# A change to a kernel

A Trainium2 kernel in raw Bass. Each change is traced through the code before it is run; then its result is given, and at the end why.

## The inputs

From the reference program:

~~~python
kernel_name = 'mk_adaln_ffn_d1_seqx_r2_4e7306'
~~~

The reference program's inputs, by name, type and shape:

~~~text
x: float32 [16, 512, 1024]
cond_1024: float32 [16, 512]
L0_cond_W3: float32 [512, 1024]
L0_cond_b3: float32 [1024]
L0_cond_W2: float32 [1024, 1024]
L0_cond_b2: float32 [1024]
L0_ffn_W_base: float32 [1024, 1024]
L0_ffn_b_base: float32 [1024]
L0_ffn_A_s: float32 [1024, 16]
L0_ffn_B_s: float32 [16, 1024]
L0_ffn_A_r: float32 [6, 1024, 16]
L0_ffn_B_r: float32 [6, 16, 1024]
L0_ffn_W_router: float32 [1024, 6]
L0_ffn_b_router: float32 [6]
~~~

## The kernel

This version passes the check below. Parts that the changes do not touch are left out, as marked.

~~~python
from contextlib import ExitStack
import concourse.bass as bass
from concourse import mybir
F32 = mybir.dt.float32
F32R = mybir.dt.float32r
ALU = mybir.AluOpType
ACT = mybir.ActivationFunctionType
AX = mybir.AxisListType
P = 128
NPROD = 7
H = 4
G11, G22, G12, G21 = range(4)
ONTO = (2, 3, 4, 6)
BATCH_OF = {G11: 0, G21: 0, G12: 1, G22: 1}
HALF_OF = {G11: 0, G21: 1, G12: 0, G22: 1}
C11, C12, C22, C21 = range(4)
GB, GA = range(2)
Q11, Q12, Q21, Q22 = range(4)
def adaln_ffn(nc, xT, condT, w3, w2, b2, wbase, bbase, acat, bcat, brouter, outT, E, R):
    NB, K, _, T = xT.shape
    NP = NB // 2
    D = K * P
    QK = w3.shape[1]
    AC = P
    assert E + (E + 1) * R <= AC
    TT = T // P
    HALF = K // 2
# ... lines 28 to 30 left out
    y_dram = nc.dram_tensor("y_scratch", (NB, K, P, T), F32, kind="Internal").ap()
    hw_dram = nc.dram_tensor("hw_scratch", (NB, AC, T), F32, kind="Internal").ap()
    logits_dram = nc.dram_tensor("logits_scratch", (NB, E, T), F32, kind="Internal").ap()
    gates_dram = nc.dram_tensor("gates_scratch", (NB, E, T), F32, kind="Internal").ap()
    with ExitStack() as ctx:
        def sb(name, shape, dt=F32, stack=ctx):
            return stack.enter_context(nc.sbuf_tensor(name, shape, dt))
        def sem(name):
            return ctx.enter_context(nc.semaphore(name))
        act_hi = sb("act_hi", [P, 2 * H, T], F32R)
        act_lo = sb("act_lo", [P, 2 * H, T], F32R)
        src = sb("src", [P, 4 * H, T])
# ... lines 43 to 45 left out
        buf3_lo = sb("buf3_lo", [P, H, T], F32R, rounded)
        rounded.close()
        buf1 = sb("buf1", [P, H, T])
        buf2 = sb("buf2", [P, H, T])
        buf3 = sb("buf3", [P, H, T])
        early = ExitStack()
        sb("early_pad0", [P, 3 * H, T], F32, early)
        w3_raw = sb("w3_raw", [P, 2, QK, D // 2], F32, early)
# ... lines 54 to 60 stand in the diff
        b3_sb = cond_b3[:, QK * NB:QK * NB + K]
        early.close()
        early = ExitStack()
        sb("early_pad2", [P, 4 * H, T], F32, early)
        s2 = sb("s2", [P, H, T], F32, early)
        sb("early_pad3", [P, (NPROD - 5) * H, T], F32, early)
        sb("early_pad4", [P, 4 * H, T], F32, early)
        s12 = sb("s12", [P, H, T], F32, early)
        r21 = sb("r21", [P, H, T], F32, early)
        r22 = sb("r22", [P, H, T], F32, early)
        early.close()
        early = ExitStack()
        wh_raw = sb("wh_raw", [P, NPROD, H, T], F32, early)
        wl_raw = sb("wl_raw", [P, NPROD, H, T], F32, early)
        early.close()
        w_hi = sb("w_hi", [P, NPROD, H, T], F32R)
        w_lo = sb("w_lo", [P, NPROD, H, T], F32R)
        stage1 = ExitStack()
        yhi = sb("yhi", [P, 2, T], F32R, stage1)
        a_hi = sb("a_hi", [P, K * AC], F32R, stage1)
        a_lo = sb("a_lo", [P, K * AC], F32R, stage1)
        h_sb = [sb("h_b", [AC, T], F32, stage1)]
        beats = sb("beats", [P, TT, E, E], F32, stage1)
# ... lines 84 to 96 stand in the diff
        earlier = sb("earlier", [P, E, E], F32, stage1)
        logits = sb("logits", [P, E, TT], F32, stage1)
        ex = sb("ex", [P, E, TT], F32, stage1)
        wtok = sb("wtok", [P, E, TT], F32, stage1)
        rank = sb("rank", [P, TT, E], F32, stage1)
        lmax = sb("lmax", [P, TT], F32, stage1)
        den = sb("den", [P, TT], F32, stage1)
        bb_sb = sb("bb_sb", [P, K], F32, stage1)
        stage1.close()
        stage1 = ExitStack()
        a_raw = sb("a_raw", [P, K * AC], F32, stage1)
        stage1.close()
        stage2 = ExitStack()
        sb("pad5", [P, D], F32, stage2)
        low_raw = sb("low_raw", [AC, D], F32, stage2)
# ... lines 112 to 114 left out
        stage2.close()
        low_hi = sb("low_hi", [AC, D], F32R)
        low_lo = sb("low_lo", [AC, D], F32R)
        ha_hi = sb("ha_hi", [AC, T], F32R)
        ha_lo = sb("ha_lo", [AC, T], F32R)
        hb_lo = sb("hb_lo", [AC, T], F32R)
        hb_hi = sb("hb_hi", [AC, T], F32R)
        hd = sb("hd", [AC, T])
# ... lines 123 to 138 stand in the diff
        w2_hi_done = sem("w2_hi_done")
        s4_hi_done = sem("s4_hi_done")
        s3_hi_done = sem("s3_hi_done")
        a22_hi_done = sem("a22_hi_done")
        w2_lo_done = sem("w2_lo_done")
        s2_hi_done = sem("s2_hi_done")
        s1_hi_done = sem("s1_hi_done")
        s1_made = sem("s1_made")
        s2_made = sem("s2_made")
        s4_made = sem("s4_made")
        s3_made = sem("s3_made")
# ... lines 150 to 158 stand in the diff
        t1_made = sem("t1_made")
        t2_made = sem("t2_made")
        t3_made = sem("t3_made")
        t4_made = sem("t4_made")
        hi_done = sem("hi_done")
        lo_done = sem("lo_done")
        op_used = sem("op_used")
        bank_done = sem("bank_done")
# ... lines 167 to 217 left out
        last_half_stored = sem("last_half_stored")
        def slot(g, n, k):
            return H * ((g + n) % 2) + k
        def op_no(g, n, k):
            return OPS * g + H * n + k + 1
        def used_no(g, n, k):
            return (H - 1) * (NPROD * g + n) + k + 1
        def group_no(g, n, j):
# ... lines 226 to 233 stand in the diff
            return 2 * i + w + 1
        def loads(g, q, n=0):
            if g < NP:
                return 16 * (g + 1)
            return 16 * (NP + {G11: 1, G21: 1, G12: 3, G22: 2}[q] * (g - NP) + n + 1)
        tile = lambda q, k: H * q + k
        STEPS = 10
        WB_ORDER = (0, 1, 3, 2, 4, 5, 6)
# ... lines 242 to 244 left out
        def _(sp):
            def load_x(i, q, k):
                sp.dma_start(src[:, tile(q, k), :], xT[2 * i + BATCH_OF[q], H * HALF_OF[q] + k]
                             ).then_inc(x_loaded[tile(q, k)], 16)
            def load_y(p, q, k):
                if q == G11:
# ... lines 251 to 257 left out
                sp.dma_start(src[:, tile(q, k), :], y_dram[2 * p + BATCH_OF[q], H * HALF_OF[q] + k]
                             ).then_inc(x_loaded[tile(q, k)], 16)
            def load_next(i, q, k):
                if i < LAST:
                    load_x(i + 1, q, k)
                else:
                    load_y(0, q, k)
            def load_w3(h, k):
                sp.dma_start(w3_raw[:, h, k], w3[h, k]).then_inc(w3_loaded[h * QK + k], 16)
            def load_w2(q, raw, k):
                sp.dma_start(raw[:, k, :], w2[q // 2, H * (q % 2) + k]).then_inc(w2_loaded[H * min(q, Q21) + k], 16)
            def load_quadrant(out, q, done):
                first = K * (q // 2) + H * (q % 2)
                sp.dma_start(out, wbase[first:first + H].rearrange("k p w -> p k w")).then_inc(done, 16)
            def store_logits(i, w):
                sp.wait_ge(h_copied, gate_no(i, w))
                sp.dma_start(logits_dram[2 * i + (w == GB)], h_sb[w][0:E, :]).then_inc(logits_stored, 16)
# ... lines 275 to 285 left out
            def load_grow(i, w):
# ... lines 287 to 289 left out
                    sp.wait_ge(hw_ready, n - 1)
                else:
                    sp.wait_ge(grow_set, 2)
                for e in range(E):
                    sp.dma_start(grow[E + e * R:E + (e + 1) * R, :],
                                 gates_dram[2 * i + (w == GB), e].partition_broadcast(R)).then_inc(grow_loaded, 16)
            def store_hw(i, w):
                sp.wait_ge(hw_ready, gate_no(i, w))
# ... lines 298 to 309 stand in the diff
            for k in range(H):
                load_x(0, G12, k)
            for k in range(H):
                load_x(0, G22, k)
            for k in range(H):
                load_w2(Q21, r21, k)
                load_w2(Q22, r22, k)
            sp.dma_start(b2_sb[:], b2).then_inc(bias_loaded, 16)
# ... lines 318 to 323 left out
            def pair(i):
# ... lines 325 to 328 left out
                if last:
                    sp.wait_ge(bank_done, group_no(i, 0, H - 1))
                    load_quadrant(wl_raw[:, 0], Q11, wl_loaded[0])
# ... lines 332 to 360 left out
                for k in range(H):
                    sp.wait_ge(lo_done, op_no(i, 5, k))
                    load_next(i, G11, k)
# ... lines 364 to 370 left out
                if last:
                    sp.wait_ge(wb_s1, H)
                    load_quadrant(wh_raw[:, 2], Q11, wh_loaded[2])
                    load_quadrant(wl_raw[:, 4], Q12, wl_loaded[4])
                for k in range(H):
                    sp.wait_ge(lo_done, op_no(i, 6, k))
                    load_next(i, G21, k)
# ... lines 378 to 385 left out
                sp.dma_start(y_dram[2 * i + 1, K - 1], buf3[:, H - 1, :]).then_inc(buf3_stored[H - 1], 16)
                if i == 0:
                    load_next(0, G12, H - 1)
                if last:
                    sp.wait_ge(bank_done, group_no(i, 5, H - 1))
                    load_quadrant(wl_raw[:, 5], Q11, wl_loaded[5])
# ... lines 392 to 417 left out
            def pair2(p):
# ... lines 419 to 434 left out
                for k in range(H):
                    sp.wait_ge(lo_done, op_no(g, 3, k))
                    sp.dma_start(src[:, tile(G12, k), :], xT[2 * p, k]).then_inc(x_loaded[tile(G12, k)], 16)
# ... lines 438 to 443 left out
                for k in range(H):
                    sp.wait_ge(lo_done, op_no(g, 4, k))
                    sp.dma_start(src[:, tile(G22, k), :], xT[2 * p, H + k]).then_inc(x_loaded[tile(G22, k)], 16)
                for j in range(H):
                    sp.wait_ge(c11_out, four(p, j))
                    sp.dma_start(outT[2 * p, j], buf1[:, j, :]).then_inc(buf1_stored[j], 16)
                    sp.dma_start(src[:, tile(G12, j), :], xT[2 * p + 1, H + j]).then_inc(x_loaded[tile(G12, j)], 16)
                for j in range(H):
                    sp.wait_ge(buf1_stored[j], 16 * (2 * g + 1))
                    sp.dma_start(buf1[:, j, :], xT[2 * p + 1, j]).then_inc(x12_loaded[j], 16)
                if p == 0:
                    store_gates(LAST, GA)
                if more:
                    for k in range(H):
                        sp.wait_ge(lo_done, op_no(g, 5, k))
                        load_y(p + 1, G11, k)
# ... lines 460 to 467 left out
                if more:
# ... lines 469 to 471 left out
                    for k in range(H):
                        sp.wait_ge(lo_done, op_no(g, 6, k))
                        load_y(p + 1, G21, k)
# ... lines 475 to 483 left out
                pair2(p)
            sp.wait_ge(c21_done, four(ALL - 1, H - 1))
            sp.dma_start(outT[2 * LAST, K - 1, :, 0:T // 2], buf2[:, H - 1, 0:T // 2]).then_inc(buf2_stored[H - 1], 16)
            sp.wait_ge(last_half_stored, 16)
            for j in range(H):
                sp.wait_ge(buf1_stored[j], 16 * 2 * ALL)
                sp.wait_ge(buf2_stored[j], 16 * ALL)
# ... lines 491 to 504 stand in the diff
                for k in ks:
# ... lines 506 to 512 stand in the diff
            def shift2_of(i, ks=range(H)):
                k = ks[-1]
                pool.wait_ge(shift_made[G22], four(i, k))
                pool.wait_ge(shift_made[G12], four(i, k))
                nc.gpsimd.tensor_tensor(shift2[:, ks[0]:k + 1], shift[:, H * G22 + ks[0]:H * G22 + k + 1],
                                        shift[:, H * G12 + ks[0]:H * G12 + k + 1], ALU.subtract
                                        ).then_inc(shift2_made, len(ks))
            def w2_high(n, raw, k):
                nc.gpsimd.tensor_copy(w_hi[:, n, k, :], raw[:, k, :]).then_inc(w2_hi_done, 1)
            for k in range(H):
                pool.wait_ge(w2_loaded[H * Q12 + k], 16)
                w2_high(1, r12, k)
            for k in range(H):
                shift_of(0, G21, (k,))
# ... lines 527 to 531 left out
            for i in range(1, NP):
                shift_of(i, G22)
                shift_of(i, G11)
                shift_of(i, G12)
                shift2_of(i)
                shift_of(i, G21)
        @block.scalar
        def _(act):
            def x_scale(i, q, k):
                t = tile(q, k)
# ... lines 542 to 547 stand in the diff
            def free(g, n, k):
                if k < H - 1:
                    act.wait_ge(op_used, used_no(g, n, k) - 2 * (H - 1))
                else:
                    act.wait_ge(bank_done, group_no(g, n, H - 1) - 2 * H)
            def high(g, n, k, first=False):
                func, source, shifted = ACT.Copy, src, False
                if n == 2:
                    source, t = buf3, k
                else:
                    q = {0: G11, 1: G21, 3: G12, 4: G22, 5: G11, 6: G21}[n]
# ... lines 559 to 570 left out
                else:
                    act.wait_ge(x_loaded[t], loads(g, q))
                    func = ACT.Copy if n == 0 else ACT.Relu
                if not first:
                    free(g, n, k)
                if shifted:
                    nc.scalar.activation(act_hi[:, slot(g, n, k), :], source[:, t, :], ACT.Identity,
                                         bias=shift[:, t:t + 1]).then_inc(hi_done, 1)
                else:
                    nc.scalar.activation(act_hi[:, slot(g, n, k), :], source[:, t, :], func).then_inc(hi_done, 1)
            def y_high(i, c, j):
                func = ACT.Copy
# ... lines 583 to 598 left out
            def copy_p0(g, j):
# ... lines 600 to 604 left out
                nc.scalar.activation(buf1[:, j, :], ps[:, j, :], ACT.Copy).then_inc(p0_copied, 1)
            def copy_u2(g, j):
# ... lines 607 to 611 left out
                nc.scalar.activation(buf2[:, j, :], ps[:, j, :], ACT.Copy).then_inc(u2_copied, 1)
            def copy_u4(g, j):
                act.wait_ge(bank_done, group_no(g, 3, j))
                if g == 0:
                    nc.scalar.activation(src[:, tile(G12, j), :], ps[:, j, :], ACT.Copy).then_inc(u4_copied, 1)
# ... lines 617 to 620 left out
                nc.scalar.activation(buf3[:, j, :], ps[:, j, :], ACT.Copy).then_inc(u4_copied, 1)
# ... lines 622 to 624 left out
            def c12(i, j):
# ... lines 626 to 628 left out
                nc.scalar.activation(buf1[:, j, :], ps[:, j, :], ACT.Relu, bias=b2_sb[:, j:j + 1]
                                     ).then_inc(c12_done, 1)
            def copy_h(i, w):
                act.wait_ge(y_used, y_no(i, C22 if w == GB else C21, H - 1))
                if i > 0:
                    act.wait_ge(hw_stored[w], 16 * i)
                nc.scalar.activation(h_sb[w][:], ps[0:AC, H_BANK[w], :], ACT.Copy).then_inc(h_copied, 1)
            def exponent(i, w):
# ... lines 637 to 675 stand in the diff
            high(0, 1, H - 1, True)
            for k in range(H):
                x_scale(0, G22, k)
            for j in range(H):
                copy_p0(0, j)
            def sum_high(n, raw, k):
                act.wait_ge(s2_made if n == 2 else s1_made, k + 1)
                nc.scalar.activation(w_hi[:, n, k, :], raw[:, k, :], ACT.Copy
# ... lines 684 to 691 left out
            nc.scalar.activation(a_hi[:], a_raw[:], ACT.Copy).then_inc(a_hi_made, 1)
            act.wait_ge(bias_loaded, 16 * 3)
            def wb_high(n, k):
# ... lines 695 to 705 left out
                nc.scalar.activation(w_hi[:, n, k, :], wl_raw[:, 2 if n == 3 else n, k, :], ACT.Copy
                                     ).then_inc(wb_hi_done, 1)
            def s3_high(k):
                act.wait_ge(s3_made, k + 1)
                nc.scalar.activation(w_hi[:, 5, k, :], r21[:, k, :], ACT.Copy).then_inc(s3_hi_done, 1)
            def pair(i):
# ... lines 712 to 722 left out
                if i == 0:
# ... lines 724 to 727 left out
                    for k in range(H):
                        act.wait_ge(s4_made, k + 1)
                        act.wait_ge(w2_lo_done, 2 * H + k + 1)
                        nc.scalar.activation(w_hi[:, 4, k, :], r12[:, k, :], ACT.Copy).then_inc(s4_hi_done, 1)
# ... lines 732 to 752 left out
                    for k in range(H):
                        act.wait_ge(w2_lo_done, 4 * H + k + 1)
                        nc.scalar.activation(w_hi[:, 6, k, :], r22[:, k, :], ACT.Copy).then_inc(a22_hi_done, 1)
# ... lines 756 to 758 left out
                    for k in range(H):
                        x_scale(1, G22, k)
                    y_high(0, C12, 3)
                    y_high(0, C22, 0)
                    for k in range(H):
                        x_scale(1, G11, k)
# ... lines 765 to 771 left out
                    for k in range(H):
                        x_scale(1, G21, k)
                else:
# ... lines 775 to 801 left out
                    for j in range(H):
# ... lines 803 to 807 left out
                        if not last:
                            x_scale(i + 1, G22, j)
# ... lines 810 to 812 left out
                    for j in range(H):
# ... lines 814 to 816 left out
                        if not last:
                            x_scale(i + 1, G11, j)
# ... lines 819 to 821 left out
                    for j in range(H):
# ... lines 823 to 825 left out
                        if not last:
                            x_scale(i + 1, G21, j)
# ... lines 828 to 831 left out
            def lr_high_a(p):
# ... lines 833 to 835 left out
                nc.scalar.activation(ha_hi[:], ha_raw[:], ACT.Copy).then_inc(lr_hi_done, 1)
            def lr_high_b(p):
# ... lines 838 to 842 left out
                nc.scalar.activation(hb_hi[:], hb_raw[:], ACT.Copy).then_inc(lr_hi_done, 1)
            def lr_high_d(p):
                act.wait_ge(hd_made, p + 1)
                act.wait_ge(lr_done, four(p, H - 1))
                nc.scalar.activation(ha_hi[:], hd[:], ACT.Copy).then_inc(lr_hi_done, 1)
            def pair2(p):
# ... lines 849 to 866 left out
                if p == 0:
                    exponent(LAST, GB)
                    act.wait_ge(low_loaded, 16)
                    nc.scalar.activation(low_hi[:], low_raw[:], ACT.Copy).then_inc(low_hi_done, 1)
# ... lines 871 to 896 left out
                        lr_high_d(p)
                if p < LAST:
                    for j in range(H):
                        high(g + 1, 0, j)
            for p in range(NP):
                pair2(p)
            act.wait_ge(c21_done, four(ALL - 1, H - 1) + 1)
            act.dma_start(outT[2 * LAST, K - 1, :, T // 2:T], buf2[:, H - 1, T // 2:T]).then_inc(last_half_stored, 16)
# ... lines 905 to 918 stand in the diff
                                        ALU.subtract).then_inc(w2_lo_done, 1)
            def w2_low(n, raw, ks=range(H)):
                for k in ks:
                    if n == 4:
                        dve.wait_ge(s4_hi_done, k + 1)
                    elif n == 5:
                        dve.wait_ge(s3_hi_done, k + 1)
                    elif n == 6:
# ... lines 927 to 933 left out
            def low(g, n, k):
                s = slot(g, n, k)
                if n == 2:
                    source = buf3[:, k, :]
                else:
                    t = tile({0: G11, 1: G21, 3: G12, 4: G22, 5: G11, 6: G21}[n], k)
                    source = src[:, t, :]
                dve.wait_ge(hi_done, op_no(g, n, k))
                if g < NP and n in (0, 1, 3, 4):
                    nc.vector.scalar_tensor_tensor(act_lo[:, s, :], source, shift[:, t:t + 1],
                                                   act_hi[:, s, :].bitcast(F32), ALU.add,
                                                   ALU.subtract).then_inc(lo_done, 1)
                elif g >= NP and n in (1, 4):
                    nc.vector.scalar_tensor_tensor(act_lo[:, s, :], source, 0.0, act_hi[:, s, :].bitcast(F32),
                                                   ALU.max, ALU.subtract).then_inc(lo_done, 1)
                else:
                    nc.vector.tensor_tensor(act_lo[:, s, :], source, act_hi[:, s, :].bitcast(F32),
                                            ALU.subtract).then_inc(lo_done, 1)
            def t1(g, k):
# ... lines 953 to 960 stand in the diff
                else:
                    dve.wait_ge(x_loaded[t], loads(g, G12))
                    dve.wait_ge(x_loaded[a], loads(g, G11))
                    nc.vector.tensor_tensor(src[:, t, :], src[:, t, :], src[:, a, :], ALU.subtract
                                            ).then_inc(t1_made, 1)
            def t2(g, k):
                dve.wait_ge(t1_made, four(g, k))
# ... lines 968 to 971 left out
                if g < NP:
                    dve.wait_ge(shift2_made, four(g, k))
                    nc.vector.scalar_tensor_tensor(buf3[:, k, :], src[:, tile(G22, k), :], shift2[:, k:k + 1],
                                                   src[:, tile(G12, k), :], ALU.add, ALU.subtract
                                                   ).then_inc(t2_made, 1)
                else:
                    dve.wait_ge(x_loaded[tile(G22, k)], loads(g, G22))
                    nc.vector.scalar_tensor_tensor(buf3[:, k, :], src[:, tile(G22, k), :], 0.0,
                                                   src[:, tile(G12, k), :], ALU.max, ALU.subtract).then_inc(t2_made, 1)
            def t3(g, k):
                t = tile(G11, k)
                dve.wait_ge(t2_made, four(g, k))
                if g < NP:
                    nc.vector.scalar_tensor_tensor(src[:, t, :], buf3[:, k, :], shift[:, t:t + 1], src[:, t, :],
                                                   ALU.subtract, ALU.subtract).then_inc(t3_made, 1)
                else:
                    nc.vector.tensor_tensor(src[:, t, :], buf3[:, k, :], src[:, t, :], ALU.subtract
                                            ).then_inc(t3_made, 1)
            def t4(g, k):
                dve.wait_ge(lo_done, op_no(g, 1, k))
                if g < NP:
                    t = tile(G21, k)
                    nc.vector.scalar_tensor_tensor(src[:, t, :], src[:, t, :], shift[:, t:t + 1], buf3[:, k, :],
                                                   ALU.add, ALU.subtract).then_inc(t4_made, 1)
                else:
                    nc.vector.scalar_tensor_tensor(src[:, tile(G21, k), :], src[:, tile(G21, k), :], 0.0,
                                                   buf3[:, k, :], ALU.max, ALU.subtract).then_inc(t4_made, 1)
            def add_bank(bank, bias, buf, done):
                nc.vector.scalar_tensor_tensor(buf, ps[:, bank, :], bias, buf, ALU.add, ALU.add).then_inc(done, 1)
            def c11(g, j):
                dve.wait_ge(p0_copied, four(g, j))
                dve.wait_ge(bank_done, group_no(g, 1, j))
                bias = b2_sb if g < NP else bb_sb
                add_bank(Z_BANK + (j % 2 if g > 0 else j), bias[:, j:j + 1], buf1[:, j, :], c11_done)
            def c22(g, j):
                dve.wait_ge(u4_copied, four(g, j))
                dve.wait_ge(bank_done, group_no(g, 5, j))
                bias = b2_sb if g < NP else bb_sb
                if g == 0:
                    dve.wait_ge(t4_made, j + 1)
                    nc.vector.scalar_tensor_tensor(buf3[:, j, :], ps[:, j, :], bias[:, H + j:H + j + 1],
                                                   src[:, tile(G12, j), :], ALU.add, ALU.add).then_inc(c22_done, 1)
                else:
                    add_bank(j, bias[:, H + j:H + j + 1], buf3[:, j, :], c22_done)
            def c21(g, j):
                dve.wait_ge(u2_copied, four(g, j))
                dve.wait_ge(bank_done, group_no(g, 6, j))
                bias = b2_sb if g < NP else bb_sb
                add_bank(j, bias[:, H + j:H + j + 1], buf2[:, j, :], c21_done)
# ... lines 1021 to 1038 left out
            over_experts = [P, TT, E]
            pairs = [P, TT, E, E]
            by_token = lambda v: v[:].rearrange("p e t -> p t e")
            def gate_logits(i, w):
# ... lines 1043 to 1045 left out
                nc.vector.tensor_tensor(tok, tok, br_sb[:, :].unsqueeze(1).to_broadcast(over_experts),
                                        ALU.add).then_inc(gate_step, 1)
# ... lines 1048 to 1052 left out
            def gate_weights(i, w):
# ... lines 1054 to 1063 left out
                then_next(nc.vector.tensor_tensor(gates, gates, den[:, :].unsqueeze(2).to_broadcast(over_experts),
                                                  ALU.mult))
# ... lines 1066 to 1069 left out
                then_next(nc.vector.tensor_tensor(
                    ties[:], ties[:], earlier[:, :, :].unsqueeze(1).to_broadcast(pairs), ALU.mult))
                then_next(nc.vector.tensor_tensor(beats[:], beats[:], ties[:], ALU.add))
                then_next(nc.vector.reduce_sum(rank[:], beats[:], axis=AX.X))
                if n > 1:
                    dve.wait_ge(gates_stored, 16 * (n - 1))
                nc.vector.scalar_tensor_tensor(by_token(wtok), rank[:], 1.5, gates, ALU.is_lt, ALU.mult
                                               ).then_inc(gates_ready, 1)
                assert step[0] == STEPS
            def gate_apply(i, w):
                n = gate_no(i, w)
                h = h_sb[w]
# ... lines 1082 to 1111 stand in the diff
                    low(0, 1, k - 1)
            t1(0, 0)
            low(0, 1, H - 1)
            for k in range(1, H):
                t1(0, k)
            def sums(k):
                dve.wait_ge(w2_loaded[H * Q21 + k], 32)
                nc.vector.tensor_tensor(s12[:, k, :], r21[:, k, :], r22[:, k, :], ALU.add).then_inc(s1_made, 1)
                dve.wait_ge(s1_made, k + 1)
                nc.vector.tensor_tensor(s2[:, k, :], s12[:, k, :], r11[:, k, :], ALU.subtract).then_inc(s2_made, 1)
            sums(0)
            for k in range(H):
                t2(0, k)
                if k + 1 < H:
                    sums(k + 1)
# ... lines 1127 to 1133 stand in the diff
                    low(0, 3, k)
                c11(0, 0)
                c11(0, 1)
                for k in range(H):
                    dve.wait_ge(s2_made, k + 1)
                    dve.wait_ge(w2_lo_done, H + k + 1)
                    nc.vector.tensor_tensor(r12[:, k, :], r12[:, k, :], s2[:, k, :], ALU.subtract).then_inc(s4_made, 1)
                for k in range(H):
                    w2_low(4, r12, (k,))
                    low(0, 4, k)
# ... lines 1144 to 1150 left out
                for k in range(H):
                    nc.vector.tensor_tensor(r21[:, k, :], r11[:, k, :], r21[:, k, :], ALU.subtract).then_inc(s3_made, 1)
# ... lines 1153 to 1158 left out
                for j in range(H):
                    low(0, 5, j)
# ... lines 1161 to 1168 left out
                low(0, 6, 0)
                low(0, 6, 1)
                y_low(0, C12, 2)
                low(0, 6, 2)
                low(0, 6, 3)
# ... lines 1174 to 1180 left out
            def wb_sum_1(k):
                dve.wait_ge(wl_loaded[2], 16)
                dve.wait_ge(wh_loaded[2], 16)
                nc.vector.tensor_tensor(wl_raw[:, 2, k, :], wl_raw[:, 2, k, :], wh_raw[:, 2, k, :],
                                        ALU.add).then_inc(wb_s1, 1)
# ... lines 1186 to 1200 left out
            def pair(i):
                if i == 0:
                    first_pair()
                else:
                    c21(i - 1, H - 1)
                    y_low(i - 1, C21, 0)
                    for j in range(H):
                        low(i, 1, j)
# ... lines 1209 to 1211 left out
                    for j in range(H):
                        low(i, 2, j)
# ... lines 1214 to 1219 left out
                    for j in range(H):
                        low(i, 3, j)
# ... lines 1222 to 1225 left out
                    for j in range(H):
                        low(i, 4, j)
# ... lines 1228 to 1236 left out
                    for j in range(H):
                        low(i, 5, j)
# ... lines 1239 to 1247 left out
                    for j in range(H):
                        low(i, 6, j)
# ... lines 1250 to 1261 left out
                if i == 0:
                    c21(0, 0)
                    y_low(0, C22, 1)
                    low(1, 0, 0)
                    t1(1, 0)
                    low(1, 0, 1)
                    y_low(0, C22, 2)
                    c21(0, 1)
                    low(1, 0, 2)
                    y_low(0, C22, 3)
                    low(1, 0, 3)
# ... lines 1273 to 1275 left out
                else:
                    for j in range(H):
                        low(i + 1, 0, j)
# ... lines 1279 to 1307 left out
            def c11_add_low(p, j):
                dve.wait_ge(c11_done, four(NP + p, j))
                dve.wait_ge(lr_done, four(p, j))
                nc.vector.tensor_tensor(buf1[:, j, :], ps[:, Z_BANK + j % 2, :], buf1[:, j, :],
                                        ALU.add).then_inc(c11_low, 1)
            def c11_add_x(p, j):
                dve.wait_ge(c11_low, four(p, j))
                dve.wait_ge(x_loaded[tile(G12, j)], loads(NP + p, G12, 1))
                nc.vector.tensor_tensor(buf1[:, j, :], src[:, tile(G12, j), :], buf1[:, j, :],
                                        ALU.add).then_inc(c11_out, 1)
# ... lines 1318 to 1321 left out
            def u4_add_x(p, j):
                dve.wait_ge(u4_copied, four(NP + p, j))
                dve.wait_ge(x_loaded[tile(G12, j)], loads(NP + p, G12, 2))
                nc.vector.tensor_tensor(buf3[:, j, :], src[:, tile(G12, j), :], buf3[:, j, :],
                                        ALU.add).then_inc(x22_added, 1)
            def u2_add_x(p, j):
                dve.wait_ge(u2_copied, four(NP + p, j))
                dve.wait_ge(x_loaded[tile(G22, j)], loads(NP + p, G22, 1))
                nc.vector.tensor_tensor(buf2[:, j, :], src[:, tile(G22, j), :], buf2[:, j, :],
                                        ALU.add).then_inc(x21_added, 1)
            def pair2(p):
# ... lines 1333 to 1336 left out
                for j in range(H):
                    low(g, 1, j)
# ... lines 1339 to 1341 left out
                for j in range(H):
                    low(g, 2, j)
# ... lines 1344 to 1358 left out
                for j in range(H):
                    low(g, 3, j)
# ... lines 1361 to 1369 left out
                for j in range(H):
                    low(g, 4, j)
# ... lines 1372 to 1379 left out
                if p == 0:
                    for k in range(H):
                        wb_sum_3(k)
                    for j in range(H):
                        low(g, 5, j)
                        wb_low(5, j)
                for j in range(H):
                    if p > 0:
                        low(g, 5, j)
# ... lines 1389 to 1396 left out
                for j in range(H):
                    low(g, 6, j)
# ... lines 1399 to 1410 left out
                for j in range(H):
                    if p < LAST:
                        low(g + 1, 0, j)
# ... lines 1414 to 1420 left out
            for h in range(2):
                part = slice(h * T // 2, (h + 1) * T // 2)
                nc.vector.scalar_tensor_tensor(buf2[:, H - 1, part], ps[:, H - 1, part], bb_sb[:, K - 1:K],
                                               buf2[:, H - 1, part], ALU.add, ALU.add).then_inc(c21_done, 1)
        @block.tensor
        def _(pe):
            def three(out, wh, wl, a_h, a_l, start, stop, onto=False):
                nc.tensor.matmul(out, wh, a_h, start=start, stop=False, skip_group_check=onto)
                nc.tensor.matmul(out, wh, a_l, start=False, stop=False, skip_group_check=onto)
                return nc.tensor.matmul(out, wl, a_h, start=False, stop=stop, skip_group_check=onto)
# ... lines 1431 to 1458 stand in the diff
                        pe.wait_ge(c21_done, four(g - 1, j))
                elif n == 1:
                    if g == 0:
                        pe.wait_ge(q_ready, 2)
                    elif j >= 2:
                        pe.wait_ge(c11_done, four(g, j - 2))
                    elif g == 1:
                        pe.wait_ge(c11_done, H)
# ... lines 1467 to 1480 left out
            def group(g, n, j, low_rank=None):
                bank_free(g, n, j)
                bank = j if n != 1 else Z_BANK + j % 2
                cols = slice(j * P, (j + 1) * P)
                for k in range(H):
# ... lines 1486 to 1491 left out
                    s = slot(g, n, k)
                    mm = three(ps[:, bank, :], w_hi[:, n, k, cols], w_lo[:, n, k, cols], act_hi[:, s, :],
                               act_lo[:, s, :], k == 0 and n not in ONTO, k == H - 1 and low_rank is None, n in ONTO)
                    if j == H - 1 and k < H - 1:
                        mm.then_inc(op_used, 1)
                if low_rank is not None:
# ... lines 1498 to 1500 left out
                    cols = slice((H * f + j) * P, (H * f + j + 1) * P)
                    mm = three(ps[:, bank, :], low_hi[:, cols], low_lo[:, cols], hi[:, :], lo[:, :], False, True,
                               n in ONTO)
                mm.then_inc(bank_done, 1)
            def first_groups(n):
                onto = n in ONTO
                for k in range(H):
                    pe.wait_ge(lo_done, op_no(0, n, k))
                    pe.wait_ge(w2_lo_done, H * n + k + 1)
                    for j in range(H):
                        if k == 0:
                            bank_free(0, n, j)
                        cols = slice(j * P, (j + 1) * P)
                        mm = three(ps[:, Z_BANK + j if n == 1 else j, :], w_hi[:, n, k, cols], w_lo[:, n, k, cols],
                                   act_hi[:, slot(0, n, k), :], act_lo[:, slot(0, n, k), :], k == 0 and not onto,
                                   k == H - 1, onto)
                        if k == H - 1:
# ... lines 1518 to 1525 stand in the diff
                if f == 0:
                    if i > 0:
                        pe.wait_ge(h_copied, gate_no(i - 1, w))
                    else:
                        pe.wait_ge(c11_done, H_BANK[w] - Z_BANK + 1)
                pe.wait_ge(ylo_done, y_no(i, c, j))
                buf = {C11: buf1_lo, C12: buf1_lo, C22: buf3_lo, C21: buf2_lo}[c]
                s = (y_no(i, c, j) - 1) % 2
                cols = slice(f * AC, (f + 1) * AC)
                three(ps[0:AC, H_BANK[w], :], a_hi[:, cols], a_lo[:, cols], yhi[:, s, :], buf[:, j, :],
                      f == 0, f == K - 1).then_inc(y_used, 1)
# ... lines 1537 to 1562 left out
            def low_rank_c11(p, j):
# ... lines 1564 to 1571 left out
                cols = slice(j * P, (j + 1) * P)
                three(ps[:, Z_BANK + j % 2, :], low_hi[:, cols], low_lo[:, cols], ha_hi[:, :], ha_lo[:, :],
# ... lines 1574 to 1595 left out
def kernel(x, cond_1024, L0_cond_W3, L0_cond_b3, L0_cond_W2, L0_cond_b2, L0_ffn_W_base, L0_ffn_b_base, L0_ffn_A_s,
# ... lines 1597 to 1601 left out
    x, cond, w3, b3, w2, b2, wbase, bbase, a_s, b_s, a_r, b_r, w_router, b_router = (
# ... lines 1603 to 1613 left out
    arrays = {
        "xT": x.transpose(0, 2, 1).reshape(nb, k, P, t),
        "condT": np.concatenate([cond.T.reshape(q // P, P, nb).transpose(1, 0, 2).reshape(P, -1), columns(b3)], axis=1),
        "w3": w3.reshape(q // P, P, 2, d // 2).transpose(2, 0, 1, 3),
        "w2": w2.reshape(k, P, 2, d // 2).transpose(2, 0, 1, 3),
# ... lines 1619 to 1633 left out
~~~

## The check

Each version is built for the chip and then run in the instruction-level simulator with its race detector on. The run must end, and the outputs must be finite and agree with the reference within bounds. A version can fail by a data race, a semaphore race, a deadlock, NaN or inf, wrong values, a read of memory that it has not written, or a refusal by the build. The simulator fills memory that was never written with NaN and refuses most reads of bytes that still belong to an earlier tile.

## Change 1, to the kernel above

~~~diff
--- before.py
+++ after.py
@@ -54,7 +54,6 @@
         r11 = sb("r11", [P, H, T], F32, early)
         r12 = sb("r12", [P, H, T], F32, early)
         sb("early_pad1", [P, 3 * H, T], F32, early)
-        qrow = sb("qrow", [NB, D], F32, early)
         zeros = sb("zeros", [P, T], mybir.dt.bfloat16, early)
         cond_b3 = sb("cond_b3", [P, QK * NB + K], F32, early)
         cond_sb = cond_b3[:, 0:QK * NB].rearrange("p (k b) -> p k b", b=NB)
@@ -84,13 +83,11 @@
         ties = sb("ties", [P, TT, E, E], F32, stage1)
         sb("pad7", [P, T - 2 * TT * E * E], F32, stage1)
         b2_sb = sb("b2_sb", [P, K], F32, stage1)
-        q1 = sb("q1", [P, K, NB], F32, stage1)
         qn = sb("qn", [P, K, NB], F32, stage1)
         vsum = sb("vsum", [P, 4 * H], F32, stage1)
         shift = sb("shift", [P, 4 * H], F32, stage1)
         shift2 = sb("shift2", [P, H], F32, stage1)
-        ident = sb("ident", [P, P], F32, stage1)
-        sb("pad8", [P, T - K - 2 * K * NB - 9 * H - P], F32, stage1)
+        sb("pad8", [P, T - K - K * NB - 9 * H], F32, stage1)
         h_sb.append(sb("h_a", [AC, T], F32, stage1))
         grow = sb("grow", [AC, T], F32, stage1)
         br_sb = sb("br_sb", [P, E], F32, stage1)
@@ -123,16 +120,14 @@
         ps = ctx.enter_context(nc.psum_tensor("ps", [P, 8, T], F32))
         Z_BANK = 4
         H_BANK = {GA: 6, GB: 7}
-        Q_BANK, QT_BANK, WARM_BANK = 4, 6, 0
-        q_tok = [ps[:, QT_BANK + h, 0:HALF * NB].rearrange("p (m b) -> p m b", b=NB) for h in range(2)]
+        Q_BANK, WARM_BANK = 4, 0
+        q_banks = [ps[:, Q_BANK:Q_BANK + HALF, h * NB:(h + 1) * NB] for h in range(2)]
         warm_set = sem("warm_set")
         cond_loaded = sem("cond_loaded")
         bias_loaded = sem("bias_loaded")
         w3_loaded = [sem(f"w3_loaded{n}") for n in range(2 * QK)]
         w2_loaded = [sem(f"w2_loaded{n}") for n in range(3 * H)]
         q_sum = sem("q_sum")
-        q_copied = sem("q_copied")
-        q_turned = sem("q_turned")
         q_biased = sem("q_biased")
         q_ready = sem("q_ready")
         first_hi_done = sem("first_hi_done")
@@ -150,9 +145,9 @@
         const_step = sem("const_step")
         grow_set = sem("grow_set")
         x_loaded = [sem(f"x_loaded{t}") for t in range(4 * H)]
-        first_sum = sem("first_sum")
+        first_x_rest = sem("first_x_rest")
+        first_w2_rest = sem("first_w2_rest")
         first_mean = sem("first_mean")
-        first_x1 = sem("first_x1")
         x_scaled = {q: sem(f"x_scaled{q}") for q in (G11, G22, G21)}
         shift_made = [sem(f"shift_made{q}") for q in ("a1", "b2", "t1", "a2")]
         shift2_made = sem("shift2_made")
@@ -226,8 +221,8 @@
             return OPS * g + H * n + j + 1
         def four(g, j):
             return H * g + j + 1
-        def scaled_no(i, q, k):
-            return H * (i - (q == G11)) + k + 1
+        def scaled_no(i, k):
+            return H * i + k + 1
         def y_no(i, c, j):
             return 4 * H * i + H * c + j + 1
         def gate_no(i, w):
@@ -298,12 +293,17 @@
                 sp.dma_start(hw_dram[2 * i + (w == GB)], h_sb[w][:]).then_inc(hw_stored[w], 16)
             load_w3(0, 0)
             load_w3(0, 2)
+            sp.dma_start(src[0:P // 2, tile(G11, 0), :], xT[0, 0, 0:P // 2]).then_inc(x_loaded[tile(G11, 0)], 16)
+            sp.dma_start(r11[0:P // 2, 0, :], w2[0, 0, 0:P // 2]).then_inc(w2_loaded[H * Q11], 16)
             load_w3(1, 0)
-            load_x(0, G11, 0)
+            load_w2(Q11, r11, 1)
+            load_x(0, G11, 2)
             load_w3(1, 2)
-            for k in range(1, H):
-                load_x(0, G11, k)
+            load_w3(1, 3)
+            for k in range(2, H):
                 load_w2(Q11, r11, k)
+                if k + 1 < H:
+                    load_x(0, G11, k + 1)
             for k in range(H):
                 load_x(0, G21, k)
                 load_w2(Q12, r12, k)
@@ -491,14 +491,11 @@
                 sp.wait_ge(buf3_stored[j], 16 * ALL)
         @block.gpsimd
         def _(pool):
-            nc.gpsimd.memset(ident[:], 0.0).then_inc(const_step, 1)
             nc.gpsimd.memset(earlier[:], 0.0).then_inc(const_step, 1)
             nc.gpsimd.memset(grow[:], 1.0).then_inc(grow_set, 1)
             pool.wait_ge(grow_set, 1)
             nc.gpsimd.memset(grow[0:E, :], 0.0).then_inc(grow_set, 1)
-            pool.wait_ge(const_step, 2)
-            nc.gpsimd.affine_select(out=ident[:], in_=ident[:], compare_op=ALU.not_equal, fill=1.0, base=0,
-                                    pattern=[[-1, P]], channel_multiplier=1).then_inc(const_step, 1)
+            pool.wait_ge(const_step, 1)
             for e in range(1, E):
                 nc.gpsimd.memset(earlier[:, e, 0:e], 1.0).then_inc(const_step, 1)
             def shift_of(i, q, ks=range(H)):
@@ -506,7 +503,7 @@
                     if q == G12:
                         pool.wait_ge(t1_made, four(i, k))
                     else:
-                        pool.wait_ge(x_scaled[q], scaled_no(i, q, k))
+                        pool.wait_ge(x_scaled[q], scaled_no(i, k))
                 at = slice(H * q + ks[0], H * q + ks[0] + len(ks))
                 nc.gpsimd.tensor_scalar(shift[:, at], vsum[:, at], 1.0 / T, None,
                                         ALU.mult).then_inc(shift_made[q], len(ks))
@@ -542,6 +539,8 @@
                 act.wait_ge(x_loaded[t], 16 * (i + 1))
                 if i == 0:
                     act.wait_ge(q_ready, 1 + HALF_OF[q])
+                    if t == tile(G11, 0):
+                        act.wait_ge(first_x_rest, 16)
                 nc.scalar.activation(src[:, t, :], src[:, t, :], ACT.Identity,
                                      scale=qn[:, H * HALF_OF[q] + k, 2 * i + BATCH_OF[q]:2 * i + BATCH_OF[q] + 1],
                                      accum_out=vsum[:, t:t + 1]).then_inc(x_scaled[q], 1)
@@ -637,39 +636,27 @@
                 act.wait_ge(shift_ready, gate_no(i, w))
                 nc.scalar.activation(ex[:], logits[:], ACT.Exp).then_inc(exp_done, 1)
             def first_hi(k):
-                act.wait_ge(first_x1, k + 1)
                 act.wait_ge(first_mean, k + 1)
                 nc.scalar.activation(act_hi[:, slot(0, 0, k), :], src[:, tile(G11, k), :], ACT.Identity,
                                      bias=shift[:, tile(G11, k):tile(G11, k) + 1]).then_inc(hi_done, 1)
             def first_w2(k):
                 act.wait_ge(w2_loaded[H * Q11 + k], 16)
+                if k == 0:
+                    act.wait_ge(first_w2_rest, 16)
                 nc.scalar.activation(w_hi[:, 0, k, :], r11[:, k, :], ACT.Copy).then_inc(first_hi_done, 1)
-            def first_total(k):
-                t = tile(G11, k)
-                act.wait_ge(x_loaded[t], 16)
-                nc.scalar.activation(act_lo[:, slot(0, 1, k), :], src[:, t, :], ACT.Copy,
-                                     accum_out=vsum[:, t:t + 1]).then_inc(first_sum, 1)
             act.dma_start(cond_b3[:], condT).then_inc(cond_loaded, 16)
             act.dma_start(w3_raw[:, 0, 1], w3[0, 1]).then_inc(w3_loaded[1], 16)
             act.dma_start(w3_raw[:, 0, 3], w3[0, 3]).then_inc(w3_loaded[3], 16)
+            act.dma_start(src[P // 2:P, tile(G11, 0), :], xT[0, 0, P // 2:P]).then_inc(first_x_rest, 16)
+            act.dma_start(r11[P // 2:P, 0, :], w2[0, 0, P // 2:P]).then_inc(first_w2_rest, 16)
+            act.dma_start(src[:, tile(G11, 1), :], xT[0, 1]).then_inc(x_loaded[tile(G11, 1)], 16)
             act.dma_start(w3_raw[:, 1, 1], w3[1, 1]).then_inc(w3_loaded[QK + 1], 16)
-            act.dma_start(r11[:, 0, :], w2[0, 0]).then_inc(w2_loaded[H * Q11], 16)
-            act.dma_start(w3_raw[:, 1, 3], w3[1, 3]).then_inc(w3_loaded[QK + 3], 16)
-            first_total(0)
-            first_w2(0)
-            first_hi(0)
-            first_total(1)
-            first_w2(1)
-            act.wait_ge(q_sum, 2)
-            nc.scalar.activation(qrow[:, D // 2:D], ps[0:NB, Q_BANK + 1, :], ACT.Copy).then_inc(q_copied, 1)
-            first_total(2)
-            first_hi(1)
-            first_w2(2)
-            first_total(3)
-            first_hi(2)
-            first_w2(3)
-            x_scale(0, G21, 0)
-            first_hi(3)
+            for k in range(H):
+                x_scale(0, G11, k)
+                first_w2(k)
+                if k == H - 1:
+                    x_scale(0, G21, 0)
+                first_hi(k)
             for k in range(1, H):
                 x_scale(0, G21, k)
                 high(0, 1, k - 1, True)
@@ -905,14 +892,12 @@
         @block.vector
         def _(dve):
             def condition(h):
-                part = q1[:, h * HALF:(h + 1) * HALF, :]
-                scaled = qn[:, h * HALF:(h + 1) * HALF, :]
+                part = qn[:, h * HALF:(h + 1) * HALF, :]
                 bias = b3_sb[:, h * HALF:(h + 1) * HALF].unsqueeze(2).to_broadcast([P, HALF, NB])
-                dve.wait_ge(q_turned, h + 1)
-                nc.vector.tensor_tensor(part, q_tok[h], bias, ALU.add).then_inc(q_biased, 1)
-                dve.wait_ge(q_biased, 2 * h + 1)
-                nc.vector.tensor_scalar(scaled, part, 0.0, float(T), ALU.max, ALU.mult).then_inc(q_biased, 1)
-                nc.vector.tensor_scalar(part, part, 0.0, None, ALU.max).then_inc(q_ready, 1)
+                dve.wait_ge(q_sum, h + 1)
+                nc.vector.tensor_tensor(part, q_banks[h], bias, ALU.add).then_inc(q_biased, 1)
+                dve.wait_ge(q_biased, h + 1)
+                nc.vector.tensor_scalar(part, part, 0.0, float(T), ALU.max, ALU.mult).then_inc(q_ready, 1)
             def first_w2_low(k):
                 dve.wait_ge(first_hi_done, k + 1)
                 nc.vector.tensor_tensor(w_lo[:, 0, k, :], r11[:, k, :], w_hi[:, 0, k, :].bitcast(F32),
@@ -953,8 +938,7 @@
                 t, a = tile(G12, k), tile(G11, k)
                 if g < NP:
                     dve.wait_ge(x_loaded[t], 16 * (g + 1))
-                    if g > 0:
-                        dve.wait_ge(x_scaled[G11], scaled_no(g, G11, k))
+                    dve.wait_ge(x_scaled[G11], scaled_no(g, k))
                     nc.vector.scalar_tensor_tensor(src[:, t, :], src[:, t, :], qn[:, k, 2 * g + 1:2 * g + 2],
                                                    src[:, a, :], ALU.mult, ALU.subtract,
                                                    accum_out=vsum[:, t:t + 1]).then_inc(t1_made, 1)
@@ -1082,30 +1066,18 @@
                 dve.wait_ge(grow_loaded, 16 * E * n)
                 nc.vector.tensor_tensor(h[:], h[:], grow[:], ALU.mult).then_inc(hw_ready, 1)
             nc.vector.memset(zeros[:], 0.0).then_inc(warm_set, 1)
-            dve.wait_ge(q_sum, 1)
-            nc.vector.tensor_copy(qrow[:, 0:D // 2], ps[0:NB, Q_BANK, :]).then_inc(q_copied, 1)
             dve.wait_ge(cond_loaded, 16)
             condition(0)
-            def first_scale(k):
+            def first_shift(k):
                 t = tile(G11, k)
-                dve.wait_ge(x_loaded[t], 16)
-                dve.wait_ge(q_ready, 1)
-                dve.wait_ge(first_sum, k + 1)
-                nc.vector.tensor_scalar(src[:, t, :], src[:, t, :], qn[:, k, 0:1], None,
-                                        ALU.mult).then_inc(first_x1, 1)
-                nc.vector.tensor_tensor(shift[:, t:t + 1], vsum[:, t:t + 1], q1[:, k, 0:1],
+                dve.wait_ge(x_scaled[G11], scaled_no(0, k))
+                nc.vector.tensor_scalar(shift[:, t:t + 1], vsum[:, t:t + 1], 1.0 / T, None,
                                         ALU.mult).then_inc(first_mean, 1)
-            first_scale(0)
-            first_w2_low(0)
-            low(0, 0, 0)
-            first_scale(1)
-            for k in range(1, H):
+            for k in range(H):
+                first_shift(k)
                 first_w2_low(k)
-                if k < H - 1:
-                    first_scale(k + 1)
-                if k == 2:
-                    condition(1)
                 low(0, 0, k)
+            condition(1)
             for k in range(H):
                 w2_low(1, r12, (k,))
                 if k > 0:
@@ -1127,7 +1099,7 @@
                 w2_low(2, s2, (k,))
                 low(0, 2, k)
             dve.wait_ge(bias_loaded, 16 * 3)
-            dve.wait_ge(const_step, 2 + E)
+            dve.wait_ge(const_step, E)
             def first_pair():
                 for k in range(H):
                     w2_low(3, s12, (k,))
@@ -1431,28 +1403,22 @@
             def project(h, ks):
                 for k in ks:
                     pe.wait_ge(w3_loaded[h * QK + k], 16)
-                    mm = nc.tensor.matmul(ps[0:NB, Q_BANK + h, :], cond_sb[:, k, :], w3_raw[:, h, k, :],
-                                          start=(k == 0), stop=(k == QK - 1))
+                    for m in range(HALF):
+                        mm = nc.tensor.matmul(ps[:, Q_BANK + m, h * NB:(h + 1) * NB],
+                                              w3_raw[:, h, k, m * P:(m + 1) * P], cond_sb[:, k, :],
+                                              start=(k == 0), stop=(k == QK - 1))
                 if k == QK - 1:
                     mm.then_inc(q_sum, 1)
-            def turn(h):
-                pe.wait_ge(q_copied, h + 1)
-                for m in range(HALF):
-                    cols = slice((h * HALF + m) * P, (h * HALF + m + 1) * P)
-                    tr = nc.tensor.transpose(q_tok[h][:, m, :], qrow[:, cols], ident[0:NB, 0:NB])
-                tr.then_inc(q_turned, 1)
             def warm(count):
                 for _ in range(count):
                     nc.tensor.matmul(ps[:, WARM_BANK, :], zeros[:, 0:P], zeros[:], start=True, stop=True)
             pe.wait_ge(warm_set, 1)
-            warm(6)
+            warm(7)
             pe.wait_ge(cond_loaded, 16)
             project(0, range(QK))
+            warm(4)
             project(1, (0,))
-            pe.wait_ge(const_step, 3)
-            turn(0)
-            project(1, range(1, QK))
-            warm(1)
+            warm(2)
             def bank_free(g, n, j):
                 if n == 0:
                     if g > 0:
@@ -1518,8 +1484,8 @@
                             mm.then_inc(bank_done, 1)
                     if k < H - 1:
                         mm.then_inc(op_used, 1)
-                    if k == 0 and n == 0:
-                        turn(1)
+                    if n == 0 and k < 2:
+                        project(1, ((1,), (2, 3))[k])
             def project_y(i, c, j):
                 w = GA if c in (C11, C21) else GB
                 f = j if c in (C11, C12) else H + j
~~~

### Trace

1. Diff in order.
- `qrow` leaves the early overlay, so `zeros` and `cond_b3` move down. `q1` and `ident` leave stage1, and `pad8` is resized.
- `QT_BANK`, `q_tok` are replaced by `q_banks` (banks 4..7, columns `h*NB:(h+1)*NB`). `q_copied`, `q_turned`, `first_sum`, `first_x1` go; `first_x_rest`, `first_w2_rest` come.
- `scaled_no` drops its quadrant argument.
- SP loads: x tile 0 and `r11` slice 0 are split by partitions 0..63 / 64..127; the order changes.
- gpsimd: `ident` memset and select are removed, and the `const_step` counts change.
- ACT: `x_scale` gains a wait; `first_total` and the qrow copy go; a new loop over k is added.
- DVE: `condition` reads PSUM directly; `t1` always waits `x_scaled`; `first_shift` replaces `first_scale`; `condition(1)` moves after the loop.
- PE: `project` makes four matmuls per k, `turn` goes, warm counts change, and `project(1, ...)` parts move into `first_groups(0)`.

2. Stage1 space. Before: K + 2·K·NB + 9H + P + pad8 = T. After: K + K·NB + 9H + (T − K − K·NB − 9H) = T. The later tiles `h_a`, `grow` and on keep their addresses.

3. Early overlay. PSUM shape [P, 8, T] gives T = 512, and H = 4. `w3_raw` follows `early_pad0` (3 units of H·T). With QK = 4 and D = 1024 it spans 2 units, 3..5; then `r11` 5..6, `r12` 6..7, `early_pad1` 7..10, and `zeros` and `cond_b3` start at 10, which is `w_lo[3]` slice 0. `s2` sits at 4..5, on top of `w3_raw[:, 1]`. Question: can `sums` overwrite `w3_raw[:, 1, k]` before the delayed `project(1, ...)` reads it? `sums(0)` comes on DVE after `condition(1)`, which has `dve.wait_ge(q_sum, h + 1)` with value 2, and that increment sits on the last `project(1)` matmul. Closed. The same wait precedes `w2_low(3, s12, (0,))`, the writer of the new bytes of `zeros` and `cond_b3`, and PE's warm calls stand ahead of that matmul in order.

4. Loads. w3: SP gives (0,0), (0,2), (1,0), (1,2), (1,3); ACT gives (0,1), (0,3), (1,1). All eight occur once. x G11: tile 0 in halves, tile 1 from ACT, tile 2 from SP, tile 3 in the loop at k = 2. `r11`: slice 0 in halves, slice 1, then 2 and 3 in the loop. The halves have separate semaphores; `x_scale` waits `first_x_rest` for tile 0 and `first_w2` waits `first_w2_rest` for k = 0. The DVE readers of these bytes follow `x_scaled` or `first_hi_done`.

5. `const_step`: one memset of `earlier` plus E − 1 row memsets is E, matching `dve.wait_ge(const_step, E)`. The gpsimd wait of 1 follows the only memset issued before it with that increment.

6. Mean. Before, shift was the raw sum times `q1`; now it is the sum of x·(q·T), times 1/T, the same value. `x_scaled[G11]` now gets H increments in pair 0, so `scaled_no(i, k)` = H·i + k + 1 agrees, for the gpsimd and `t1` users too.

7. `project`. The stationary operand is a 128-column slice of `w3_raw` and the moving operand is `cond_sb[:, k, :]`, giving [P, NB] in bank 4 + m. This matches [P, HALF, NB] of `part`. `start` at k = 0 for h = 1 clears the bits of banks 4..7; the Trainium skill (PSUM page) says this leaves data intact, and h = 0's group is already complete. No interleaved group loses its bits. Values are sound.

8. Bank access. Question: what orders `project(1, (0,))` against DVE's read in `condition(0)`? DVE waits `q_sum` 1 and reads banks 4..7. PE issues `warm(4)` and then `project(1, (0,))` into banks 4..7 after waiting `w3_loaded[QK]` only. Nothing orders these. The bytes are disjoint (columns 0..NB−1 against NB..2·NB−1), but the PSUM page says that different addresses in one bank and quadrant still collide. This is a possible fault that depends on the DMA arrival and the delay of the warm matmuls. The later `project(1, (1,))` comes after `lo_done` 1, hence after `condition(0)`.

9. ACT and DVE order at the start, run by hand. DVE: `condition(0)` brings `q_ready` to 1. k = 0: ACT `x_scale(0, G11, 0)` waits `q_ready` 1 + 0 and raises `x_scaled`; `first_w2(0)`; `first_hi(0)` waits `first_mean` 1. DVE `first_shift(0)` raises it, `first_w2_low(0)`, and `low(0, 0, 0)` waits `hi_done` 1. This flows. k = 1 and k = 2 are alike: `hi_done` reaches 3 and `lo_done` 3.

10. PE meanwhile: `first_groups(0)` k = 0 needs `lo_done` 1, then `project(1, (1,))`; k = 1 needs `lo_done` 2, then `project(1, (2, 3))`, whose last matmul raises `q_sum` to 2. So PE can deliver the second half of q.

11. k = 3 on ACT: `x_scale(0, G11, 3)`, `first_w2(3)`, then `if k == H - 1: x_scale(0, G21, 0)` and only after it `first_hi(3)`. With q = G21, `HALF_OF[q]` is 1, so `act.wait_ge(q_ready, 1 + HALF_OF[q])` asks for 2.

12. Who raises `q_ready` to 2? The increment is on the last instruction of `condition`, once per call, so `condition(1)` must run. DVE places `condition(1)` after `for k in range(H)`. The last trip runs `first_shift(3)`, `first_w2_low(3)`, `low(0, 0, 3)`. `low` has `dve.wait_ge(hi_done, op_no(g, n, k))`, with op_no(0, 0, 3) = 4.

13. Could `hi_done` reach 4 otherwise? Its increments up to then are `first_hi(0..2)`, giving 3. The fourth is `first_hi(3)`, behind the blocked `x_scale`; `high(0, 1, 0, True)` is later still on ACT. DVE waits for ACT's `first_hi(3)`, and ACT waits for DVE's `condition(1)`: a closed cycle, independent of timing. The removed code had `if k == 2: condition(1)` before `low(0, 0, 2)`, so DVE had no such dependence on `first_hi(3)`.

14. Weighing. The ACT/DVE cycle is certain on every schedule. PE then stops at `lo_done` 4 in `first_groups(0)`, k = 3. The bank sharing in step 8 arises earlier in time but touches disjoint bytes and overlaps only on some timings. The forecast is a deadlock, with ACT held at `q_ready` 2 and DVE at `hi_done` 4; a bank conflict report is the lesser alternative.

Verdict before the run: it deadlocks (chance of passing: 3 in 100).

### Result

The version failed with a data race.

~~~text
PsumBankConflict: PSUM bank conflict (core 0): DVE READ(ps) and the earlier PE WRITE(ps) both use PSUM bank 4, partitions 0-31, and nothing orders them: the earlier instruction is PE instruction #28 and engine DVE is only synchronized with PE instructions through #23.
Prior Instruction I-9031 :  PE Matmult wait:S[w3_loaded4]>=16 out=[dt.float32@ps_set+2064:[[4096, 128], [1, 16]]] in=[dt.float32@cond_b3_set:[[72, 128], [1, 16]], dt.float32@w3_raw_set+2048:[[4096, 128], [1, 128]]] start_tensor_calc=True stop_tensor_calc=False tile_size=(128, 128) tile_position=(0, 0) 
Current Instruction I-5159 : DVE TensorTensor wait:S[q_sum]>=1 out=[dt.float32@qn_set:[[128, 128], [1, 64]]] in=[dt.float32@ps_set+2048:[[4096, 128], [512, 4], [1, 16]], dt.float32@cond_b3_set+64:[[72, 128], [1, 4], [0, 16]]] op=AluOpType.add  update:S[q_biased]++1
~~~

## Trying a fix

Step 8 found it: PE I-9031, waiting `w3_loaded4`, writes bank 4 columns from 16; DVE I-5159, `condition(0)`, reads the bank, synchronized only through PE #23, not #28. PE needs `q_biased` 1. The cycle of steps 11 to 13 also needs `condition(1)` before `low(0, 0, 3)`.

~~~diff
--- before.py
+++ after.py
@@ -1077,6 +1077,7 @@
                 first_shift(k)
                 first_w2_low(k)
+                if k == H - 1:
+                    condition(1)
                 low(0, 0, k)
-            condition(1)
             for k in range(H):
                 w2_low(1, r12, (k,))
@@ -1418,4 +1419,5 @@
             project(0, range(QK))
             warm(4)
+            pe.wait_ge(q_biased, 1)
             project(1, (0,))
             warm(2)
~~~

`q_biased` 1 completes the read of banks 4 to 7 before PE writes them again; its second increment follows `q_sum` 2, hence that wait. `condition(1)` needs only `lo_done` 2 and `w2_lo_done` 2, both reached before k = 3, and frees `x_scale(0, G21, 0)`. `sums(0)` still follows it, so the `w3_raw` overlay holds. The remaining risk is a race in a left-out line that these two faults hid. Chance of passing: 89 in 100.

The patched version passed the check.

The pass confirms the two edits together, in the simulator and not on a chip; neither was run alone. The wait on `q_biased` cures the conflict with no more order than needed, and gives up the overlap of `condition(0)`'s read with `project(1, (0,))`. "needs only `lo_done` 2 and `w2_lo_done` 2" is false: `project` also waits for `w3_loaded`. The cycle's "also needs" is too strong: `x_scale(0, G21, 0)` after `first_hi(3)` would break it too.

## Why change 1 failed

By the Trainium skill's PSUM page, two engines' accesses are kept apart by bank and 32-partition quadrant, so disjoint columns do not help. Before the change separate banks protected these lines: `project(1, ...)` wrote bank 5 while DVE's `qrow` copy read bank 4 and `condition(0)` bank 6. On a chip, accesses that overlap in time give `PSUM_COLLISION` and mostly wrong read data; `warm(4)` only delays the write.

The trace in hindsight. Step 8 found the exact pair and rule, and step 14 then misranked it: it "touches disjoint bytes and overlaps only on some timings". Disjoint bytes do not matter by the rule step 8 had itself cited. Step 14 also weighed timing, whereas the message objects because "nothing orders them". The printed check includes a race detector, and both accesses come before the `first_hi(3)` cycle, so a missing edge there is met first.

The cycle of steps 11 to 13 holds in the code, but no run shows it: the first stopped earlier, and the patched version lacks it, since `condition(1)` now stands before `low(0, 0, 3)`.

To carry over. When a change packs two PSUM results into columns of the same banks, require an ordering edge between one engine's read of the first and PE's write of the second, by bank and quadrant. Rank a missing edge by where the accesses stand in the program, ahead of a later deadlock, even if their bytes are disjoint.
